# Two-layer transformer with self-attention, cross-attention and a gated feed-forward

A Trainium2 kernel in Tile, and a series of changes to it. Each change is traced through the code, then its result is given.

The kernel walks a list of units: in each layer, five groups of four heads of self-attention for every batch, then the same of cross-attention for every batch, then a feed-forward unit for every batch. `main` scores one key chunk at a time on the tensor engine, subtracts the row maximum held in `u.mrow`, takes `Exp` on the scalar engine and, one chunk late through `flush`, multiplies by the values and adds into `u.o`. Beside it, `give` hands out groups of maxima for coming units, and `steps` runs norms, projections and loads from the queues in `chains` against a clock of rounds. `Pace` keeps a model of engine times and picks one of eight PSUM banks for each new tile; a bank counts as taken from `Pace.give` until a reader is seen or `unread` frees it. The code fixes the order in which instructions are issued, and tracked dependencies between tiles supply the waits between engines.

## The inputs

The reference program's inputs, by name, type and shape:

~~~text
x: float32 [4, 512, 320]
ctx_768: float32 [4, 1601, 192]
L0_xattn_n1_g: float32 [320]
L0_xattn_n1_b: float32 [320]
L0_xattn_q1: float32 [320, 320]
L0_xattn_k1: float32 [320, 320]
L0_xattn_v1: float32 [320, 320]
L0_xattn_o1_w: float32 [320, 320]
L0_xattn_o1_b: float32 [320]
L0_xattn_n2_g: float32 [320]
L0_xattn_n2_b: float32 [320]
L0_xattn_q2: float32 [320, 320]
L0_xattn_k2: float32 [192, 320]
L0_xattn_v2: float32 [192, 320]
L0_xattn_o2_w: float32 [320, 320]
L0_xattn_o2_b: float32 [320]
L0_xattn_n3_g: float32 [320]
L0_xattn_n3_b: float32 [320]
L0_xattn_ff_w1: float32 [320, 2560]
L0_xattn_ff_b1: float32 [2560]
L0_xattn_ff_w2: float32 [1280, 320]
L0_xattn_ff_b2: float32 [320]
L1_xattn_n1_g: float32 [320]
L1_xattn_n1_b: float32 [320]
L1_xattn_q1: float32 [320, 320]
L1_xattn_k1: float32 [320, 320]
L1_xattn_v1: float32 [320, 320]
L1_xattn_o1_w: float32 [320, 320]
L1_xattn_o1_b: float32 [320]
L1_xattn_n2_g: float32 [320]
L1_xattn_n2_b: float32 [320]
L1_xattn_q2: float32 [320, 320]
L1_xattn_k2: float32 [192, 320]
L1_xattn_v2: float32 [192, 320]
L1_xattn_o2_w: float32 [320, 320]
L1_xattn_o2_b: float32 [320]
L1_xattn_n3_g: float32 [320]
L1_xattn_n3_b: float32 [320]
L1_xattn_ff_w1: float32 [320, 2560]
L1_xattn_ff_b1: float32 [2560]
L1_xattn_ff_w2: float32 [1280, 320]
L1_xattn_ff_b2: float32 [320]
~~~

## The kernel

This version passes the check below. Parts that the changes do not touch are left out, as marked.

~~~python
from collections import deque
from contextlib import ExitStack
import concourse.bass as bass
import concourse.tile as tile
from concourse import mybir
from concourse.masks import make_identity
from concourse._compat import with_exitstack
F32 = mybir.dt.float32
F32R = mybir.dt.float32r
I32 = mybir.dt.int32
AF = mybir.ActivationFunctionType
ALU = mybir.AluOpType
AX = mybir.AxisListType
PSUM = bass.MemoryType.PSUM
B, N, D = 4, 512, 320
S2, CTX = 1601, 192
H, DH = 20, 16
FF = 4 * D
L = 2
EPS = 1e-5
P = 128
NQ = N // P
G, HG = 5, 4
GD = HG * DH
SLOT = 32
GT = GD // SLOT
VW = DH + 1
NC2 = (S2 + P - 1) // P
DK = [(0, 0, 112), (1, 112, 112), (2, 224, 96)]
CK = [(0, 0, 96), (1, 96, 96)]
KB = CTX // 32
QT = (NC2 - 1) * 32
TAIL = S2 - 4 * QT
PIECE = (QT + 32) // 4
NHC = FF // P
AHEAD = 8
PARTS = [(0, 2 * HG), (2 * HG, H)]
FK = [(0, 0, P), (1, P, P)]
REST = D - 2 * P
NAMES = (
    "n1_g n1_b q1 k1 v1 o1_w o1_b n2_g n2_b q2 k2 v2 o2_w o2_b n3_g n3_b ff_w1 ff_b1 ff_w2 ff_b2"
).split()
class Pace:
    def __init__(self):
        self.at = {"PE": 0.0, "ACT": 0.0, "DVE": 0.0}
        self.free = [i * 1e-6 for i in range(8)]
        self.ready = [0.0] * 8
        self.bank_of = {}
        self.tiles = {}
        self.mode = None
        self.opens = {}
    def first(self):
        i = min(range(8), key=lambda i: self.free[i])
        assert self.free[i] < 1e8, self.bank_of
        return i
    def give(self, i, t):
        self.bank_of = {n: k for n, k in self.bank_of.items() if k != i}
        self.bank_of[t.tensor.name] = i
        self.opens[i] = self.free[i]
        self.free[i] = 1e9
    def unread(self, t):
        b = self.bank_of[t.tensor.name]
        self.free[b] = self.ready[b]
    def see(self, r):
        i = r.ins
        kind = type(i).__name__
        banks = {self.bank_of.get(x.bass_ap.tensor.name) for x in list(i.ins) + list(i.outs) if hasattr(x, "bass_ap")}
        banks.discard(None)
        sizes = []
        for x in list(i.outs) + list(i.ins):
            if hasattr(x, "bass_ap"):
                n = 1
                for _, k in list(x.ap)[1:]:
                    n *= k
                sizes.append(n)
        if kind == "InstMatmult":
            (b,) = banks
            mode = tuple(i.tile_size or (P, P))
            if mode != self.mode:
                self.at["PE"] = max([self.at["PE"], *self.tiles.values()]) + 0.25
                self.tiles, self.mode = {}, mode
            pos = tuple(i.tile_position or (0, 0))
            self.at["PE"] = max(self.at["PE"], self.opens.get(b, 0.0) + 0.1)
            one = i.ins[0].dtype == F32R
            cost = max(sizes[0] * (1 if one else 4) / 2280, 0.06)
            self.tiles[pos] = max(self.tiles.get(pos, 0.0), self.at["PE"]) + cost
            self.ready[b] = self.tiles[pos]
            return r
        eng = "ACT" if "Activat" in str(i.engine) else "DVE"
        n = max(sizes)
        cost, more, late = (0.112 + n / 1400, 0.14, 0.1) if eng == "ACT" else (0.042 + n / 960, 0.12, 0.17)
        start = max([self.at[eng]] + [self.ready[b] + late for b in banks])
        self.at[eng] = start + cost
        for b in banks:
            self.free[b] = start + cost + more
        return r
def slices(n, k):
    out, at = [], 0
    for i in range(k):
        w = n // k + (i < n % k)
# ... lines 101 to 104 left out
def kernel_body(ctx: ExitStack, tc: tile.TileContext, x, context, ws, out):
    nc = tc.nc
    dma = nc.sync.dma_start
    const = ctx.enter_context(tc.tile_pool(name="const", bufs=1))
    wpool = ctx.enter_context(tc.tile_pool(name="weights", bufs=1))
    one = ctx.enter_context(tc.tile_pool(name="one", bufs=1))
    two = ctx.enter_context(tc.tile_pool(name="two", bufs=2))
    three = ctx.enter_context(tc.tile_pool(name="three", bufs=3))
    dram = ctx.enter_context(tc.tile_pool(name="dram", bufs=1, space=bass.MemoryType.DRAM))
    ps = ctx.enter_context(tc.tile_pool(name="ps", bufs=1, space=PSUM))
    pace_of = Pace()
    see = pace_of.see
    def bank(name, shape=(P, 512)):
        i = pace_of.first()
        t = ps.tile(list(shape), F32, tag=f"bank{i}", name=name)
        pace_of.give(i, t)
        return t
    ctx.enter_context(tc.manual_schedule())
    ident = const.tile([P, P], F32, name="ident")
    make_identity(nc, ident)
    mvs = [const.tile([P, 6, 2], F32, name=f"mv{i}") for i in range(2)]
    for mv in mvs:
        nc.gpsimd.memset(mv[:, NQ:], 1.0)
    columns_of = const.tile([P, NC2 * H * VW + SLOT - VW], F32, name="vals")
    nc.gpsimd.memset(columns_of, 1.0)
    vals = columns_of[:, : NC2 * H * VW].rearrange("p (c h w) -> p c h w", h=H, w=VW)
    nmax = [const.tile([P, (HG + 1) * NQ], F32, name=f"nmax{i}") for i in range(2)]
    for nm in nmax:
        nc.gpsimd.memset(nm[:, HG * NQ :], 0.0)
    kbuf = [const.tile([P, 4 * QT + P], F32, name=f"kT{i}") for i in range(4)]
    qbuf = [const.tile([P, 2, 2, N // 2], F32, name=f"q{i}") for i in range(5)]
    mrows = [const.tile([P, N], F32, name=f"m{i}") for i in range(2)]
    for m in mrows:
        nc.gpsimd.memset(m, 0.0)
    units_of = const.tile([P, P], F32, name="units")
    nc.gpsimd.memset(units_of, 1.0)
    fill = qbuf[3][:, 0].rearrange("p e n -> p (e n)")
    see(nc.vector.memset(fill, 1.0))
    W3 = 3 * 112
    xrows = [const.tile([P, NQ * D + W3 - D], F32, name=f"x{b}") for b in range(B)]
    for xr in xrows:
        nc.gpsimd.memset(xr[:, NQ * D :], 0.0)
    xs = [xr[:, : NQ * D].rearrange("p (t d) -> p t d", d=D) for xr in xrows]
    loaded = {}
    def load_x(b):
        src = x[b].rearrange("(c p) d -> p c d", p=P)
        def part(t):
            dma(out=xs[b][:, t], in_=src[:, t])
            loaded[b] = clock["round"] if t == NQ - 1 else 1 << 30
        return [lambda t=t: part(t) for t in range(NQ)]
    wself = wpool.tile([P, 9 * D], F32, name="wself")
    wq1, wk1, wv1 = (wself[:, i * 3 * D : (i + 1) * 3 * D].rearrange("p (k d) -> p k d", d=D) for i in range(3))
    wo = wpool.tile([P, 3, D], F32, name="wo")
    w1 = wpool.tile([P, 2, 2 * FF], F32, name="w1")
# ... lines 159 to 163 left out
    w1r = wpool.tile([P, FF], F32, name="w1r")
    w2 = wpool.tile([P, NHC, D], F32, name="w2")
# ... lines 166 to 173 left out
    own = const.tile([P, 7, N], F32, name="pr")
# ... lines 175 to 180 left out
    def place():
        these = places[at_place["kind"]]
        at_place["i"] = (at_place["i"] + 1) % len(these)
        return these[at_place["i"]]
    b1 = wpool.tile([P, 2 * NHC], F32, name="b1")
    brow = [wpool.tile([P, D], F32, name=f"brow{i}") for i in range(2)]
    lng = [wpool.tile([P, 3], F32, name=f"lng{i}") for i in range(3)]
    lnb = [wpool.tile([P, 3], F32, name=f"lnb{i}") for i in range(3)]
    loads = deque()
    def now(fs):
        for f in fs:
            f()
    def load_rows(t, w, chunks):
        return [lambda k=k, at=at, n=n: dma(out=t[:n, k, :], in_=w[at : at + n, :]) for k, at, n in chunks]
    def load_columns(t, v, chunks):
        with nc.allow_non_contiguous_dma(reason="a vector's elements go to partitions"):
            for k, at, n in chunks:
                dma(out=t[:n, k : k + 1], in_=v[at : at + n].rearrange("(p o) -> p o", o=1))
    def load_row(t, v):
        dma(out=t, in_=v.rearrange("(o d) -> o d", o=1).to_broadcast([P, D]))
    def load_bias(l, i):
        if i > 2:
            l, i = l + 1, i - 3
        if l < L:
            load_row(brow[(3 * l + i) % 2], ws[l][("o1_b", "o2_b", "ff_b2")[i]])
    def load_norm(l, i):
        for t, v in ((lng[i], ws[l][f"n{i + 1}_g"]), (lnb[i], ws[l][f"n{i + 1}_b"])):
            load_columns(t, v, FK if i == 2 else DK)
            if i == 2:
                for half in range(2):
                    load_columns(t[half * REST :], v, [(2, 2 * P, REST)])
    def load_self(l):
        return [lambda: load_norm(l, 0)] + [
            f for t, n in ((wq1, "q1"), (wk1, "k1"), (wv1, "v1")) for f in load_rows(t, ws[l][n], DK)
        ]
    def load_out(l, name):
        return load_rows(wo, ws[l][name], DK)
    def load_cross(l):
        def quarter(t, n, i):
            dma(out=t[i * 32 : (i + 1) * 32], in_=ws[l][n].rearrange("(k p) d -> p k d", p=32))
# ... lines 221 to 226 left out
    def load_ff(l):
        def small():
            load_norm(l, 2)
            with nc.allow_non_contiguous_dma(reason="a vector's elements go to partitions"):
                dma(out=b1, in_=ws[l]["ff_b1"].rearrange("(c p) -> p c", p=P))
        return [small]
    def load_first(l):
        def last_rows(half):
            dma(
                out=w1r[half * REST : (half + 1) * REST, :],
                in_=ws[l]["ff_w1"][2 * P :, half * FF : (half + 1) * FF],
            )
# ... lines 239 to 249 left out
    class Unit:
        def __init__(self, l, kind, b, g):
            self.l, self.kind, self.b, self.g = l, kind, b, g
            self.cross = kind == "cross"
            self.nkeys = S2 if self.cross else N
            self.nch = (self.nkeys + P - 1) // P
            self.cols = [c * P for c in range(self.nch)]
            if self.cross:
                self.cols = [c % 4 * QT + c // 4 * P for c in range(self.nch - 1)] + [4 * QT]
            self.keyed = False
            self.slots = []
            self.kwhen = self.qwhen = None
            self.vmade = [0, 0]
            self.made = {"q": 0, "k": 0, "kv": 0}
            self.scored = 0
            self.valued = 0
            self.steps = 2 * self.nch if kind != "ff" else 2 * NHC + NQ
            self.before = self.other = None
            self.early = False
            self.own = {}
            self.pairs = self.hT = self.q = self.kvT = None
    units = []
    for l in range(L):
        for kind in ("self", "cross"):
            for b in range(B):
                for g in range(G):
                    units.append(Unit(l, kind, b, g))
        for b in range(B):
            units.append(Unit(l, "ff", b, 0))
    at = 0
# ... lines 280 to 284 left out
    for i, u in enumerate(attn):
        u.n = i
        u.before = attn[i - 1] if i else None
        u.m = (i % (2 * B * G)) % (B * G)
        u.early = u.cross and u.m == 0
        if u.cross:
            u.kT, u.k0 = kbuf[(1, 2, 0, 3)[u.m % 4]], 0
            u.other = attn[i - (6 if u.m == 1 else 3 if u.m == 2 else 4)] if u.m else None
        else:
            part = u.m % 4 if u.m < B * G - 1 else 0
            u.kT, u.k0 = (kbuf[0], part * N) if part < 3 else (kbuf[2], 0)
            u.other = attn[i - 3] if u.m == B * G - 1 else attn[i - 4] if u.m > 3 or u.m == 3 and u.l else None
        u.qbuf = qbuf[4 if u.early else i % 4]
        u.mrow = mrows[i % 2]
    chains = {n: deque() for n in ("divide", "over", "project", "slots", "norm", "context", "early", "proj", "values")}
    clock = {"round": 0, "credit": 0.0, "lights": 0, "slots": 0, "tiles": None}
    ALIKE = ("project", "early", "proj", "values")
    LIGHT = 0.01
    stage = [0] * B
    start = {"on": True}
    def step_bank(shape, name):
        return bank(name, shape)
    def warm(n):
        ps = step_bank([P, 512], "wps")
        for _ in range(n):
            see(nc.tensor.matmul(ps[:, : 4 * P], lhsT=ident, rhs=fill, start=True, stop=True))
        pace_of.unread(ps)
    def yes():
        return True
    def add(chain, cost, f, due, ready=yes, soon=yes):
        chains[chain].append((cost if isinstance(cost, tuple) else (cost,), due, ready, soon, f))
    def late_by(n):
        if clock["tiles"] is None or sum(chains[n][0][0]) < 0.1:
            return 0
        return 0 if (n in ALIKE) == clock["tiles"] else 3
    def pick():
        heads = [
            (q[0][1] + late_by(n), n)
            for n, q in chains.items()
            if q and q[0][2]() and q[0][3]() and (q[0][0][0] != LIGHT or clock["lights"])
        ]
        return min(heads)[1] if heads else None
    def run(chain):
        costs, _, ready, _, f = chains[chain].popleft()
        assert ready(), chain
        f()
        clock["credit"] -= sum(costs)
    def pace():
        todo = []
        for q in chains.values():
            due = 1 << 30
            for costs, d, *_ in reversed(q):
                due = min(due, d)
                todo.append((due, sum(costs)))
        most = total = 0.0
        for due, cost in sorted(todo):
            total += cost
            most = max(most, total / max(1, due - clock["round"]))
        return most
    def next_cost():
        name = pick()
        return None if name is None else sum(chains[name][0][0])
    def tick():
        clock["round"] += 1
        clock["credit"] = max(-2.0, min(4.0, clock["credit"] + pace()))
    def steps(beside, lights=1):
        tick()
        clock["lights"], clock["slots"] = lights, 4
        clock["tiles"] = True if beside is None else None
        done = 0
        while True:
            name = pick()
            if name is None:
                break
            cost = sum(chains[name][0][0])
            if cost >= 0.1:
                share = (2.2, 1.1) if beside else (9.0, 9.0) if beside is False else (0.5, 0.75, 1.5)
                least = cost * share[done] if done < len(share) else 3.0
                if clock["credit"] < (3.0 if beside is False else least):
                    break
                done += 1
                if clock["tiles"] is not None:
                    clock["tiles"] = name in ALIKE
            run(name)
            if cost == LIGHT:
                clock["lights"] -= 1
            clock["slots"] -= name == "slots"
        clock["tiles"] = None
    def until(test, name):
        while not test():
            assert chains[name], name
            run(name)
    def guess_root(var):
        a, h, y = (two.tile([P, 3, 3], F32, tag=f"root{i}", name=f"root{i}")[:, :, :2] for i in range(3))
        z = two.tile([P, 6], F32, tag="root3", name="root3").rearrange("p (a b) -> p a b", b=2)
        see(nc.vector.tensor_scalar(a, var, EPS, None, ALU.add))
        see(nc.vector.tensor_scalar(
            z.bitcast(I32), a.bitcast(I32), 1, None, ALU.logical_shift_right
        ))
        see(nc.vector.tensor_scalar(y.bitcast(I32), z.bitcast(I32), -1, 0x5F3759DF, ALU.mult, ALU.add))
        eng = nc.vector if start["on"] else nc.gpsimd
        eng.tensor_scalar(h, a, -0.5, None, ALU.mult)
        return h, y, z
    def better_root(h, y, z):
        eng = nc.vector if start["on"] else nc.gpsimd
        eng.tensor_tensor(z, y, y, ALU.mult)
        eng.tensor_tensor(z, z, h, ALU.mult)
        if start["on"]:
            eng.scalar_tensor_tensor(y, z, 1.5, y, ALU.add, ALU.mult)
            return
        eng.tensor_scalar(z, z, 1.5, None, ALU.add)
        eng.tensor_tensor(y, y, z, ALU.mult)
    hn_used = []
    readers = []
    def may_overwrite():
        return len(readers) < 2 or readers[-2]()
    def add_norm(l, b, i, put, done, due):
        xb = xs[b]
        s = {}
        def stats(t):
            if t == 0:
                hn_used.append(b)
                mvs.reverse()
                s["mv"] = mvs[0]
            st = three.tile([P, 6], F32, tag="st6", name="st6")
            see(nc.vector.bn_stats(st, xb[:, t, :]))
            see(nc.vector.bn_aggr(s["mv"][:, t, :], st))
        def root(step):
            if step == 0:
                s["root"] = guess_root(s["mv"][:, :, 1])
                s["rstd"] = [s["root"][1][:, t // 2, t % 2 : t % 2 + 1] for t in range(NQ)]
            for _ in range(step + 1):
                better_root(*s["root"])
            s["round"] = clock["round"]
        def normalise(t):
            if t == 0:
                s["hn"] = one.tile([P, NQ, D + REST], F32, tag="hn", name="hn")
                s["apart"] = i < 2 and not start["on"]
            if i < 2 and not start["on"]:
                apart = s["hn"][:, t, : 3 * (W3 // 3 + 1)].rearrange("p (k n) -> p k n", k=3)[:, :, : W3 // 3]
                see(nc.vector.tensor_scalar(
                    apart, xrows[b][:, t * D : t * D + W3],
                    s["mv"][:, t, 0:1], s["rstd"][t], ALU.subtract, ALU.mult,
                ))
                s["round"] = clock["round"]
                return
            for to, at, n in ((0, 0, D), (D, D - REST, REST))[: 1 + i // 2]:
                see(nc.vector.tensor_scalar(
                    s["hn"][:, t, to : to + n], xb[:, t, at : at + n],
                    s["mv"][:, t, 0:1], s["rstd"][t], ALU.subtract, ALU.mult,
                ))
            s["round"] = clock["round"]
        def turn(k, at, n):
            if k == 0:
                s["hT"] = two.tile([P, 3, N], F32, tag="hT", name="hT")
                readers.append(done)
            ps = step_bank([P, N], "hps")
            n += REST if n == REST else 0
            for t in range(NQ):
                to = at + (k if s["apart"] else 0)
                see(nc.tensor.transpose(ps[:n, t * P : (t + 1) * P], s["hn"][:, t, to : to + n], ident))
            if start["on"] and k == 1:
                see(nc.vector.tensor_scalar(
                    s["hT"][:n, k, :], ps[:n, :],
                    lng[i][:n, k : k + 1], lnb[i][:n, k : k + 1], ALU.mult, ALU.add,
                ))
            else:
                see(nc.scalar.activation(
                    s["hT"][:n, k, :], ps[:n, :], AF.Identity,
                    bias=lnb[i][:n, k : k + 1], scale=lng[i][:n, k : k + 1],
                ))
            for t in () if start["on"] else ((0,), (1,), (2, 3))[k]:
                nc.gpsimd.tensor_tensor(xb[:, t, :], xb[:, t, :], brow[(3 * l + i) % 2], ALU.add)
            if k == 2:
                hn_used.pop()
                put(s["hT"])
        for t in range(NQ):
            add(
                "norm", LIGHT, lambda t=t: stats(t), due - 22 + t,
                (lambda: stage[b] == 3 * l + i and not hn_used and b in loaded) if t == 0 else yes,
                (lambda: b == 0 or clock["round"] >= loaded[b] + 5) if t == 0 else yes,
            )
        for step in range(2):
            add(
                "norm", 0.0 if step else LIGHT, lambda step=step: root(step), due - 18 + step, yes,
                (lambda: clock["round"] > s["round"]) if step else yes,
            )
        for t in range(NQ):
            add(
                "norm", LIGHT, lambda t=t: normalise(t), due - 13 + t, yes,
                (lambda: clock["round"] >= s["round"] + 1) if t == 0 else yes,
            )
        for k, at, n in (DK if i < 2 else FK + [(2, 2 * P, REST)]):
            add(
                "norm", 0.58, lambda k=k, at=at, n=n: turn(k, at, n), due - 6 + 2 * k,
                may_overwrite if k == 0 else yes, lambda: clock["round"] >= s["round"] + 1,
            )
    CGRP = [(c0, min(2, NC2 - c0)) for c0 in range(0, NC2, 2)]
    ctx_in = {}
    def load_context(b, i):
# ... lines 485 to 493 left out
        if rows % P:
            see(nc.vector.memset(t[rows % P // SLOT * SLOT :, full, :], 0.0))
            dma(out=t[: rows % P, full, :], in_=context[b, (c0 + full) * P : S2, :])
        ctx_in[b, i] = t, clock["round"]
    saved = [dram.tile([P, KB, QT + 32], F32, name=f"ctxT{b}") for b in range(B)]
    saved_tail = [dram.tile([CK[0][2], 2, TAIL], F32, name=f"tail{b}") for b in range(B)]
    outs_of = [dram.tile([G, P, N], F32, name=f"outs{b}") for b in range(B)]
    one_over = [dram.tile([H, N], F32, name=f"over{b}") for b in range(B)]
    def add_context(l, b, put, due, free):
        s = {}
        def tiles():
            s["cT"] = one.tile([P, KB, QT + 32], F32, tag="ctxT", name="ctxT")
            s["tail"] = one.tile([CK[0][2], 2, TAIL], F32, tag="tail", name="tail")
        def later(n):
            return lambda: clock["round"] >= s["round"] + n
        def load(k):
            if k == 0:
                tiles()
                dma(out=s["tail"], in_=saved_tail[b])
            dma(out=s["cT"][:, k : k + 2, :], in_=saved[b][:, k : k + 2, :])
            s["round"] = clock["round"]
        def save(k):
            dma(out=saved[b][:, k, :], in_=s["cT"][:, k, :])
            s["round"] = clock["round"]
        if l:
            for k in range(0, KB, 2):
                add("context", 0.0, lambda k=k: load(k), due - 14 + k, free if k == 0 else yes, later(2) if k else yes)
            add("context", 0.0, lambda: put(s), due - 2, yes, later(4))
            return
        def turn(i):
            if i == 0:
                tiles()
            c0, n = CGRP[i]
            t, _ = ctx_in.pop((b, i))
            for c in range(n):
                at = (c0 + c) * 32
                see(nc.vector.transpose(s["cT"][:, :, at : at + 32], t[:, c, :]))
            if i + 2 < len(CGRP):
                load_context(b, i + 2)
            if i + 1 == len(CGRP):
                s["last"] = t
        def tail():
            ps = step_bank([P, 2, P], "cps")
            for k, at, w in CK:
                see(nc.tensor.transpose(ps[:w, k, :TAIL], s["last"][:TAIL, 0, at : at + w], ident[:TAIL, :TAIL]))
            w = CK[0][2]
            see(nc.scalar.copy(s["tail"], ps[:w, :, :TAIL]))
# ... lines 541 to 551 left out
    def lead(u):
        if u.i == 0:
            return 0
        return units[u.i - (AHEAD - 1 if u.early else 2 if u.m == 0 else 1)].start
    def tiles_of(n):
        return [(f, min(SLOT, n - f)) for f in range(0, n, SLOT)]
    held = {"open": 0}
    def split(x, high):
        eng = nc.vector if start["on"] else nc.gpsimd
        eng.tensor_scalar(high.bitcast(F32R), x, 1.0, None, ALU.mult)
        eng.tensor_tensor(x, x, high, ALU.subtract)
    def rows_of(t, s):
        return t.rearrange("(r s) n -> s r n", s=2)[s]
# ... lines 565 to 567 left out
    def room(kind):
        n = asked[kind] - 2
        return n < 0 or len(sent[kind]) > n and clock["round"] >= sent[kind][n] + 3
    def empty(kind, left):
        while len(groups[kind]) > left:
            g = groups[kind].popleft()
            while g:
                g.popleft()()
    def stages(kind="stage"):
# ... lines 577 to 583 left out
        else:
            t = two.tile([P, 2, N // 2], F32, tag="stage", name="stage")
        return [t[:, e] for e in range(2)] + [t]
    def slots_soon(us, fs, name, kind="stage"):
        fs = list(fs)
        done = fs.pop()
        def last():
            done()
            sent[kind].append(clock["round"])
            for u in us:
                setattr(u, name, -9 if start["on"] else clock["round"])
# ... lines 595 to 602 left out
    def ready_at(r):
        return lambda: clock["slots"] > 0 and clock["round"] >= r
# ... lines 605 to 623 left out
            def free():
                return last is None or last.made["kv" if last.cross else "k"] == G and last.vmade[1] == last.nch
            if u.cross and not u.early:
                add_context(u.l, u.b, lambda s: u.own.update(kv=s["cT"], tail=s["tail"]), keys_due - 3 * apart - 2, free)
            def hold_context():
                until(lambda: "kv" in u.own, "context")
                u.kvT = u.own["kv"]
            def hold():
                until(lambda: "h" in u.own, "norm")
                u.hT = u.own["h"]
                if not u.cross:
                    u.kvT = u.own["h"]
# ... lines 636 to 741 left out
        def unread():
            return u.n < 4 or u.early or attn[u.n - 4].scored == attn[u.n - 4].nch
        def free():
            return all(v.other is None or v.other.scored == v.other.nch for v in mates or [u])
        def add_queries():
            if u.g == 0 and u.cross:
                add(chain, 0.0, hold, due - 4, yes, lambda: "h" in u.own)
            for part in range(parts):
                add(chain, (0.05 + 0.427 / parts,) * 3, lambda part=part: queries(part), units[u.i - 4].start if u.early else due - 2, unread)
# ... lines 751 to 764 left out
        def values(i, c):
            h0, h1 = PARTS[i]
            w = (h1 - h0) * DH
            ps = step_bank([P, 512], "vps")
            r = TAIL if u.cross else P
            source = u.own["tail"] if u.cross else u.kvT
            at = 0 if u.cross else c * P
            for k, _, n in tail_k:
                for f, m in tiles_of(r):
                    see(nc.tensor.matmul(
                        ps[f : f + m, :w],
                        lhsT=source[:n, k, at + f : at + f + m],
                        rhs=wv[:n, k, h0 * DH : h1 * DH],
                        start=(k == 0),
                        stop=(k == len(tail_k) - 1),
                    ))
            see(nc.scalar.copy(vals[:r, c, h0:h1, 0:DH], ps[:r, :w].rearrange("p (h d) -> p h d", d=DH)))
            u.vmade[i] += 1
# ... lines 783 to 804 left out
            def free(c, user=user):
                return u.kvT is not None and (user is None or user.valued > min(c, user.nch - 1))
# ... lines 807 to 816 left out
    def max_pairs(u):
# ... lines 818 to 822 left out
        u.pm = two.tile([P, NQ, HG, ns], F32, tag="pm", name="pm") if ns > 1 else None
        def passes(heads, outs, t, keys):
            def one_pass(e):
                for j, out in zip(heads, outs):
# ... lines 827 to 841 left out
            def reduce():
                for j, ps in zip(heads, pss):
                    see(nc.vector.tensor_reduce(to[:, j : j + 1], ps, AX.X, ALU.max, negate=(ns == 1)))
# ... lines 845 to 856 left out
            def reduce():
                for j, ps in zip(heads, pss):
                    see(nc.vector.tensor_reduce(
                        u.pm[:, :, j, full], ps[:, : NQ * w].rearrange("p (t w) -> p t w", w=w), AX.X, ALU.max
                    ))
# ... lines 862 to 869 left out
        return pairs
    def max_reduce(u):
        if u.pm is not None:
            see(nc.vector.tensor_reduce(
                u.nm.rearrange("p (j t) -> p t j", t=NQ), u.pm, AX.X, ALU.max, negate=True
            ))
    def max_end(u):
        room = two.tile([P, SLOT + 2 * NQ], F32, tag="nm2", name="nm2")
        both = room[:, :SLOT]
        turned = two.tile([P, SLOT], F32, tag="turned", name="turned")
        high, low = (both.rearrange("p (j e t) -> p e j t", j=HG, e=2)[:, e] for e in range(2))
        nm = u.nm.rearrange("p (j t) -> p j t", t=NQ)
        apart = room.rearrange("p (j e t) -> p e j t", j=HG + 1, e=2)[:, 0]
        see(nc.vector.tensor_scalar(apart.bitcast(F32R), u.nmax, 1.0, None, ALU.mult))
        see(nc.vector.tensor_tensor(low, nm, high, ALU.subtract))
        see(nc.vector.transpose(turned, both))
        to = u.mrow.rearrange("(n s) (t i r) -> s i n t r", s=DH, t=NQ, r=SLOT)[0]
        for i in range(P // SLOT):
            queue = (nc.sync, nc.scalar)[i % 2] if start["on"] else nc.sync
            queue.dma_start(out=to[i], in_=turned[i * SLOT : (i + 1) * SLOT, :])
    def add_finish(u):
        now = clock["round"]
        def turn():
            dma(out=outs_of[u.b][u.g], in_=u.o)
            if u.g == G - 1:
                divide()
        def divide():
            s = {"round": clock["round"]}
            room = one.tile([P, N], F32, tag="oturn", name="oturn")
            w = N // 4
            rows = outs_of[u.b].rearrange("g (j s) n -> (g j) s n", s=SLOT)
            def then(n, f, cost=0.0, ready=yes):
                def g():
                    f()
                    s["round"] = clock["round"]
                add("over", cost, g, now - 20, ready, lambda: clock["round"] >= s["round"] + n)
            def load(k, at, n):
                if k == 0:
                    held["open"] += 1
                    s["aT"] = one.tile([P, 3, N], F32, tag="aT", name="aT")
                dma(out=s["aT"][:n, k, :], in_=rows[at // DH : (at + n) // DH, :DH, :])
            def times(k, n):
                nc.gpsimd.tensor_tensor(s["aT"][:n, k, :], s["aT"][:n, k, :], room[:n], ALU.mult)
            def spread(k, at, n):
                dma(
# ... lines 915 to 921 left out
            for k, at, n in DK:
                then(1, lambda k=k, at=at, n=n: load(k, at, n), 0.0, (lambda: not held["open"]) if k == 0 else yes)
                if k == 0:
                    then(2, lambda: see(nc.vector.reciprocal(room[: 4 * H, :w], room[: 4 * H, :w])), LIGHT)
                    then(1, lambda: dma(out=each, in_=room[: 4 * H, :w]))
            for k, at, n in DK:
# ... lines 928 to 930 left out
        def project(aT, t, part):
            cols = slice(part * D // 2, (part + 1) * D // 2)
            ps = step_bank([P, 512], "ops")
            for k, at, n in DK:
                for f, m in tiles_of(P):
# ... lines 936 to 941 left out
                    ))
            see(nc.vector.tensor_tensor(xs[u.b][:, t, cols], ps[:, : D // 2], xs[u.b][:, t, cols], ALU.add))
        def end(aT):
            now = clock["round"]
            for t in range(NQ):
                for part in range(2):
                    add(
                        "project", (0.317,) * 3, lambda t=t, part=part: project(aT, t, part),
                        now + 6 + u.nch * t + u.nch // 2 * part, yes, lambda: clock["round"] >= now + 3,
                    )
            add("project", 0.0, done, now + 6 + u.nch * NQ)
        def done():
            held["open"] -= 1
            after(u)
        add("divide", 0.0, turn, now - 20, yes, lambda: clock["round"] >= now + 3)
    late = []
    def flush():
        for f in late:
            f()
        late.clear()
    def round_of(scores, maxima):
        todo = [f() for f in scores] + [f() for f in maxima]
        for i in range(max((len(passes) for passes, _ in todo), default=0)):
            for passes, _ in todo:
                if i < len(passes):
                    passes[i]()
        for _, then in todo:
            then()
    def main(u, give, nxt):
        pr = {}
        if at_place["kind"] != u.kind:
            at_place.update(kind=u.kind, i=min(at_place["i"], len(mine) - 1))
        def score(c, j):
            r = min(P, u.nkeys - c * P)
            rows = slice(j * SLOT, (j + 1) * SLOT)
            st = bank("st")
            keys = u.kT[rows, u.k0 + u.cols[c] : u.k0 + u.cols[c] + r].bitcast(F32R)
            def product(e):
                see(nc.tensor.matmul(st[:r, :], lhsT=keys, rhs=u.q[rows, :, e].bitcast(F32R), start=(e == 0), stop=False))
            def less_maximum():
                see(nc.tensor.matmul(
                    st[:r, :],
                    lhsT=units_of[rows, :r].bitcast(F32R),
                    rhs=u.mrow[rows, :].bitcast(F32R),
                    start=False,
                    stop=True,
                ))
            def exponential():
                p = place()
                see(nc.scalar.activation(p[:r], st[:r], AF.Exp))
                pr[c, j] = p
            return [lambda: product(0), lambda: product(1), less_maximum], exponential
        last = nxt is None or nxt.kind == "ff"
        def values(c):
            if u.g in (0, 2):
                until(lambda: units[u.i - u.g].vmade[u.g // 2] > c, "values")
            ps = bank("av")
            r = min(P, u.nkeys - c * P)
            for j in range(HG):
                head = (c * H + u.g * HG + j) * VW
                see(nc.tensor.matmul(
                    ps[j * SLOT : (j + 1) * SLOT, :],
                    lhsT=columns_of[:r, head : head + SLOT],
                    rhs=pr.pop((c, j))[:r, :],
                    start=True,
                    stop=True,
                ))
            u.valued = c + 1
            if c == 0:
                u.o = three.tile([P, N], F32, tag="o", name="o")
                see((nc.vector.tensor_copy if last else nc.scalar.copy)(u.o, ps))
            elif last:
                see(nc.vector.tensor_tensor(u.o, ps, u.o, ALU.add))
            else:
                vo = place()
                see(nc.scalar.copy(vo, ps))
                nc.gpsimd.tensor_tensor(u.o, u.o, vo, ALU.add)
            if u.valued == u.nch:
                add_finish(u)
        for c in range(u.nch):
            extra = []
            if last:
                round_of([lambda j=j: score(c, j) for j in range(HG)], [])
                tick()
            else:
                for odd in range(2):
                    if odd:
                        tick()
                    pair, rounds = give(2 * c + odd)
                    extra += rounds
                    round_of([lambda j=j: score(c, j) for j in ((2, 3) if odd else (0, 1))], pair)
            u.scored = c + 1
            if extra:
                round_of([], extra[0])
            flush()
            late.append(lambda c=c: values(c))
            steps(None, 1 if extra or c == u.nch - 1 else 3)
            for i, e in enumerate(extra[1:]):
                if i and next_cost() is not None:
                    run(pick())
                round_of([], e)
            if not last and c == u.nch - 3:
                max_reduce(nxt)
                max_end(nxt)
            if loads:
                loads.popleft()()
    ff_read = []
    norms = deque(u for u in units if u.g == 0)
    def add_norms(i):
        while norms and norms[0].i <= i + (1 if norms[0].kind == "ff" else AHEAD + 1 if norms[0].early else 6):
            u = norms.popleft()
            if u.kind == "ff":
                add_norm(u.l, u.b, 2, lambda t, u=u: setattr(u, "hT", t), lambda u=u: u in ff_read, u.start - 4)
            else:
                def done(u=u):
                    return u.made["q"] == G and (u.cross or u.made["k"] == G and u.vmade[1] == u.nch)
                due = lead(u) - 10
                add_norm(u.l, u.b, int(u.cross), lambda t, u=u: u.own.update(h=t), done, due)
    def ff_main(u, give, nxt):
        done = 0
        def beside(room, n):
            nonlocal done
            if room:
                for extra in give(done, True)[1]:
                    round_of([], extra)
            done += n
            if done == u.steps - 1 and nxt is not None and nxt.kind != "ff":
                max_reduce(nxt)
                max_end(nxt)
            steps(True)
            for _ in range(n - 1):
                steps(False)
        hc = one.tile([P, 5, N], F32, tag="ctxT", name="hid")
        hid = [hc[:, i, :] for i in range(5)]
        def full(c, pss, ahead):
            for i, ps in enumerate(pss):
                for k, at, n in FK:
                    see(nc.tensor.matmul(
                        ps,
                        lhsT=w1[:, k, i * FF + c * P : i * FF + (c + 1) * P],
                        rhs=u.hT[:, k, :],
                        start=ahead and k == 0,
                        stop=not ahead and k == 1,
                    ))
        def rests(c, pss, ahead):
            for e in range(2):
                for i, ps in enumerate(pss[e]):
                    rows = slice(i * REST, (i + 1) * REST)
                    see(nc.tensor.matmul(
                        ps,
                        lhsT=w1r[rows, (c + e) * P : (c + e + 1) * P],
                        rhs=u.hT[rows, 2, :],
                        start=ahead,
                        stop=not ahead,
                    ))
        def gate(c, pss):
            gl = mine[5 + c % 2]
            see(nc.scalar.activation(gl, pss[1], AF.Gelu, bias=b1[:, NHC + c : NHC + c + 1]))
            if c >= len(hid):
                hid.append(mine[c - 5])
            see(nc.vector.scalar_tensor_tensor(hid[c], pss[0], b1[:, c : c + 1], gl, ALU.add, ALU.mult))
        def banks():
            return [[bank("fps"), bank("fps")] for e in range(2)]
        pss = None
        for c in range(0, NHC, 2):
            ahead = pss is not None
            if not ahead:
                beside(True, 2)
# ... lines 1110 to 1138 left out
    EARLY = 7
# ... lines 1140 to 1163 left out
    def left(v):
        return sum(map(len, v.pairs))
    def at_hand(v):
        return not (v.qwhen is None or v.kwhen is None) and clock["round"] >= max(v.qwhen, v.kwhen) + 3
# ... lines 1168 to 1173 left out
    def giver(u):
# ... lines 1175 to 1184 left out
        last = clock["round"]
        def give(h, alone=False):
            nonlocal owed, last
            rounds = []
            went = clock["round"] - last if alone else 1
            last = clock["round"]
            total = 0
            most = 0.0
            urgent = None
            for v in coming:
                if v not in ahead:
                    total += v.steps
                    continue
                total += left(v)
                rest = v.start - (7 if alone else 4) - clock["round"]
                if rest > 0:
                    most = max(most, (total - rest * (not alone)) / (2 * rest))
                if left(v) and (rest == 1 or alone and rest < 1):
                    urgent = urgent or v
                    owed = max(owed, 1.0 if alone and rest > -4 else (left(v) + 1) // 2)
            owed += most * went if total else 0.0
            while owed >= 1.0 and any(left(v) for v in ahead) and not (alone and rounds and rest > -4):
                hand = [v for v in ahead if left(v) and all(v.pairs) and at_hand(v)]
                v = hand[0] if hand else next(v for v in ahead if left(v))
                if not hand and v.start - 4 - clock["round"] > 1:
                    break
                if u.kind == "self" and ahead[-1].early and urgent is None:
                    v = ahead[-1]
                    if v not in hand:
                        break
                at_once(v)
                rounds.append([f for q in v.pairs if q for f in q.popleft()])
                owed -= 1.0
            owed = min(owed, 2.0)
            for v in ahead:
                mine = v.pairs[h % 2]
                if mine and not alone and at_hand(v):
                    return mine.popleft(), rounds
            return [], rounds
# ... lines 1224 to 1273 left out
_INS = ["x", "ctx_768"] + [f"L{l}_xattn_{n}" for l in range(L) for n in NAMES]
def kernel(**inputs):
# ... lines 1276 to 1282 left out
    for name in _INS:
        a = _np.ascontiguousarray(inputs[name])
        arrays[f"in_{name}_dram"] = a
        args[name] = nc.dram_tensor(
            f"in_{name}_dram", a.shape, _mybir.dt.from_np(a.dtype), kind="ExternalInput"
        ).ap()
    y = nc.dram_tensor("out_0_dram", (B, N, D), F32, kind="ExternalOutput").ap()
# ... lines 1290 to 1295 left out
~~~

## The check

Each version is built for the chip and then run in the instruction-level simulator with its race detector on. The run must end, and the outputs must be finite and agree with the reference within bounds. A version can fail by a data race (a PSUM bank conflict among them), a semaphore race, a deadlock, NaN or inf, wrong values, a read of memory that it has not written, or a refusal by the build. The simulator fills memory that was never written with NaN and refuses most reads of bytes that still belong to an earlier tile. Tile gives a tile its slot at its first write; tiles of one tag take their slots in the order in which the code first writes them, while other ready work may be reordered; a deadlock over slots is found when the kernel is built.

## Change 1, to the kernel above

~~~diff
--- before.py
+++ after.py
@@ -88,7 +88,9 @@
             return r
         eng = "ACT" if "Activat" in str(i.engine) else "DVE"
         n = max(sizes)
-        cost, more, late = (0.112 + n / 1400, 0.14, 0.1) if eng == "ACT" else (0.042 + n / 960, 0.12, 0.17)
+        cost, more, late = (0.112 + n / 1400, 0.16, 0.1) if eng == "ACT" else (0.065 + n / 960, 0.16, 0.17)
+        if eng == "DVE" and not banks:
+            cost = 0.13 + n / 5900 if "Transpose" in kind else 0.18 + n / 960
         start = max([self.at[eng]] + [self.ready[b] + late for b in banks])
         self.at[eng] = start + cost
         for b in banks:
@@ -1033,14 +1035,19 @@
             u.scored = c + 1
             if extra:
                 round_of([], extra[0])
+            ends = not last and c == u.nch - 3
+            early = ends and not any(nxt.pairs)
             flush()
+            if early:
+                max_reduce(nxt)
+                max_end(nxt)
             late.append(lambda c=c: values(c))
             steps(None, 1 if extra or c == u.nch - 1 else 3)
             for i, e in enumerate(extra[1:]):
                 if i and next_cost() is not None:
                     run(pick())
                 round_of([], e)
-            if not last and c == u.nch - 3:
+            if ends and not early:
                 max_reduce(nxt)
                 max_end(nxt)
             if loads:
~~~

The change alters the costs by which `Pace` orders the PSUM banks, and moves `max_reduce(nxt)` and `max_end(nxt)` ahead of `steps` when `nxt.pairs` is empty. Two things are to be checked: whether `first` still returns only banks whose earlier tile has had its last read issued, and whether every pass that fills `nxt.pm` and `nxt.nm`, those in `extra[1:]` included, precedes `max_reduce(nxt)`.

`Pace.give` puts `free[i]` at 1e9, and `see` lowers it when an ACT or DVE reader is issued; `first` demands less than 1e8. The new constants move only the finite number, so a bank awaiting its read still cannot be picked.

The `give` of `main` pops groups of maxima into `rounds` before any is issued. Of a self unit's eight groups, three calls return one each and `owed` (0.5, then 1.17) takes a round of two; three remain. The second call at `c == u.nch - 3` has five ticks left, so `rest == 1` and `owed` rises to at least `(3 + 1) // 2`: two rounds enter `extra` and both queues are empty. `extra[0]` is issued, `extra[1]` waits behind `steps`, and `early` is true.

With `u.pm` None, `max_end` reads all 20 columns of `u.nmax`. The memset covers columns 16 to 19; those that `extra[1]` reduces come later. On the first use of an `nmax` buffer they have not been written.

Verdict: it reads memory that it has not written, or goes out of bounds.

Result: the version read memory that it had not written, or went out of bounds.

~~~text
RuntimeError: Attempt to read data for sbuf tensor nmax1_89 (id: 11) accessed memory that's partially uninitialized
~~~

## Change 2, to the kernel above

~~~diff
--- before.py
+++ after.py
@@ -267,7 +267,7 @@
             self.before = self.other = None
             self.early = False
             self.own = {}
-            self.pairs = self.hT = self.q = self.kvT = None
+            self.pairs = self.hT = self.q = self.kvT = self.o = self.av = None
     units = []
     for l in range(L):
         for kind in ("self", "cross"):
@@ -995,7 +995,10 @@
         def values(c):
             if u.g in (0, 2):
                 until(lambda: units[u.i - u.g].vmade[u.g // 2] > c, "values")
-            ps = bank("av")
+            more = not last and u.cross and c % 2 == 0 and c + 1 < u.nch
+            begin = u.av is None
+            ps = bank("av") if begin else u.av
+            u.av = ps if more else None
             r = min(P, u.nkeys - c * P)
             for j in range(HG):
                 head = (c * H + u.g * HG + j) * VW
@@ -1003,11 +1006,13 @@
                     ps[j * SLOT : (j + 1) * SLOT, :],
                     lhsT=columns_of[:r, head : head + SLOT],
                     rhs=pr.pop((c, j))[:r, :],
-                    start=True,
-                    stop=True,
+                    start=begin,
+                    stop=not more,
                 ))
             u.valued = c + 1
-            if c == 0:
+            if more:
+                return
+            if u.o is None:
                 u.o = three.tile([P, N], F32, tag="o", name="o")
                 see((nc.vector.tensor_copy if last else nc.scalar.copy)(u.o, ps))
             elif last:
~~~

The change lets `values` sum two key chunks of a cross unit in one `av` bank before adding them to `u.o`. Two things are to be checked: whether each `start=begin` matmul clears only the quadrant of its own head, so that the other heads' sums survive, and whether `bank` always finds a free bank while `u.av` stays open across the next chunk's rounds.

Head `j` writes `ps[j * SLOT : (j + 1) * SLOT, :]`, 32 partitions by 512 fp32 columns: one quadrant of a 2 KiB bank. The Trainium skill (PSUM — Partial Sum Buffer) says that a `first_mm` matmul clears the bits of its bank only on the quadrants it writes. Four starts thus clear four separate regions, and at odd `c` each head adds onto its own sum. With `nch` 13, `more` holds for c = 0, 2, ..., 10; chunk 12 opens and closes its own bank, so all 13 chunks reach `u.o` and the last call reaches `add_finish`.

An even `values(c)` runs in the `flush` of chunk c + 1, its partner in that of c + 2. Until the copy its bank stays at 1e9. A self unit counts 8 groups of maxima for 16 columns, and a cross unit 26 for 48 banks of 512 keys and 4 of tails: two heads, two banks each. A round holds two `st` banks and one group, or two groups: 4 banks, 5 of 8 with `u.av`. `round_of` issues their reads in `then()` before it returns, so `first` finds a bank.

Verdict: it passes the check.

Result: the version passed the check.

## Change 3, to the kernel above

This one passes the check and is taken as given; later changes start from it.

~~~diff
--- before.py
+++ after.py
@@ -959,12 +959,16 @@
         for f in late:
             f()
         late.clear()
-    def round_of(scores, maxima):
+    def round_of(scores, maxima, turn=False):
         todo = [f() for f in scores] + [f() for f in maxima]
-        for i in range(max((len(passes) for passes, _ in todo), default=0)):
-            for passes, _ in todo:
-                if i < len(passes):
-                    passes[i]()
+        if len(todo) == 3 and turn and [len(p) for p, _ in todo] == [3, 3, 2]:
+            for j, i in [(0, 0), (1, 0), (0, 1), (1, 1), (2, 0), (2, 1), (0, 2), (1, 2)]:
+                todo[j][0][i]()
+        else:
+            for i in range(max((len(passes) for passes, _ in todo), default=0)):
+                for passes, _ in todo:
+                    if i < len(passes):
+                        passes[i]()
         for _, then in todo:
             then()
     def main(u, give, nxt):
~~~

## Change 4, on top of change 3

~~~diff
--- before.py
+++ after.py
@@ -88,7 +88,9 @@
             return r
         eng = "ACT" if "Activat" in str(i.engine) else "DVE"
         n = max(sizes)
-        cost, more, late = (0.112 + n / 1400, 0.14, 0.1) if eng == "ACT" else (0.042 + n / 960, 0.12, 0.17)
+        cost, more, late = (0.112 + n / 1400, 0.16, 0.1) if eng == "ACT" else (0.065 + n / 960, 0.16, 0.17)
+        if eng == "DVE" and not banks:
+            cost = 0.13 + n / 5900 if "Transpose" in kind else 0.18 + n / 960
         start = max([self.at[eng]] + [self.ready[b] + late for b in banks])
         self.at[eng] = start + cost
         for b in banks:
@@ -297,7 +299,7 @@
         u.qbuf = qbuf[4 if u.early else i % 4]
         u.mrow = mrows[i % 2]
     chains = {n: deque() for n in ("divide", "over", "project", "slots", "norm", "context", "early", "proj", "values")}
-    clock = {"round": 0, "credit": 0.0, "lights": 0, "slots": 0, "tiles": None}
+    clock = {"round": 0, "credit": 0.0, "lights": 0, "slots": 0, "tiles": None, "beside": True}
     ALIKE = ("project", "early", "proj", "values")
     LIGHT = 0.01
     stage = [0] * B
@@ -317,11 +319,11 @@
         if clock["tiles"] is None or sum(chains[n][0][0]) < 0.1:
             return 0
         return 0 if (n in ALIKE) == clock["tiles"] else 3
-    def pick():
+    def pick(heavy=True):
         heads = [
             (q[0][1] + late_by(n), n)
             for n, q in chains.items()
-            if q and q[0][2]() and q[0][3]() and (q[0][0][0] != LIGHT or clock["lights"])
+            if q and (heavy or sum(q[0][0]) < 0.1) and q[0][2]() and q[0][3]() and (q[0][0][0] != LIGHT or clock["lights"] > 0 and (clock["beside"] or q[0][1] <= clock["round"] + 0))
         ]
         return min(heads)[1] if heads else None
     def run(chain):
@@ -352,8 +354,10 @@
         clock["lights"], clock["slots"] = lights, 4
         clock["tiles"] = True if beside is None else None
         done = 0
+        clock["beside"] = beside is not None
+        heavy = True
         while True:
-            name = pick()
+            name = pick(heavy)
             if name is None:
                 break
             cost = sum(chains[name][0][0])
@@ -361,8 +365,12 @@
                 share = (2.2, 1.1) if beside else (9.0, 9.0) if beside is False else (0.5, 0.75, 1.5)
                 least = cost * share[done] if done < len(share) else 3.0
                 if clock["credit"] < (3.0 if beside is False else least):
-                    break
+                    if beside is not None:
+                        break
+                    heavy = False
+                    continue
                 done += 1
+                clock["beside"] = True
                 if clock["tiles"] is not None:
                     clock["tiles"] = name in ALIKE
             run(name)
@@ -370,6 +378,7 @@
                 clock["lights"] -= 1
             clock["slots"] -= name == "slots"
         clock["tiles"] = None
+        clock["beside"] = True
     def until(test, name):
         while not test():
             assert chains[name], name
@@ -406,9 +415,27 @@
                 hn_used.append(b)
                 mvs.reverse()
                 s["mv"] = mvs[0]
-            st = three.tile([P, 6], F32, tag="st6", name="st6")
-            see(nc.vector.bn_stats(st, xb[:, t, :]))
-            see(nc.vector.bn_aggr(s["mv"][:, t, :], st))
+            if start["on"]:
+                st = three.tile([P, 6], F32, tag="st6", name="st6")
+                see(nc.vector.bn_stats(st, xb[:, t, :]))
+                see(nc.vector.bn_aggr(s["mv"][:, t, :], st))
+                return
+            if t == 0:
+                s["st"] = two.tile([P, NQ, 6], F32, tag="st24", name="st24")
+            see(nc.vector.bn_stats(s["st"][:, t, :], xb[:, t, :]))
+        def join():
+            st, mv = s["st"], s["mv"]
+            apart = two.tile([P, NQ], F32, tag="apart", name="apart")
+            mean, var = mv[:, :NQ, 0], mv[:, :NQ, 1]
+            nc.gpsimd.tensor_tensor(apart, st[:, :, 1], st[:, :, 4], ALU.subtract)
+            nc.gpsimd.tensor_tensor(mean, st[:, :, 1], st[:, :, 4], ALU.add)
+            nc.gpsimd.tensor_tensor(var, st[:, :, 2], st[:, :, 5], ALU.add)
+            nc.gpsimd.tensor_tensor(apart, apart, apart, ALU.mult)
+            nc.gpsimd.tensor_scalar(mean, mean, 0.5, None, ALU.mult)
+            nc.gpsimd.tensor_scalar(apart, apart, 0.25, None, ALU.mult)
+            nc.gpsimd.tensor_scalar(var, var, 1.0 / D, None, ALU.mult)
+            nc.gpsimd.tensor_tensor(var, var, apart, ALU.add)
+            s["round"] = clock["round"]
         def root(step):
             if step == 0:
                 s["root"] = guess_root(s["mv"][:, :, 1])
@@ -460,18 +487,20 @@
                 put(s["hT"])
         for t in range(NQ):
             add(
-                "norm", LIGHT, lambda t=t: stats(t), due - 22 + t,
+                "norm", LIGHT, lambda t=t: stats(t), due - 28 + t,
                 (lambda: stage[b] == 3 * l + i and not hn_used and b in loaded) if t == 0 else yes,
                 (lambda: b == 0 or clock["round"] >= loaded[b] + 5) if t == 0 else yes,
             )
+        if not start["on"]:
+            add("norm", 0.0, join, due - 24)
         for step in range(2):
             add(
-                "norm", 0.0 if step else LIGHT, lambda step=step: root(step), due - 18 + step, yes,
-                (lambda: clock["round"] > s["round"]) if step else yes,
+                "norm", 0.0 if step else LIGHT, lambda step=step: root(step), due - 24 + step, yes,
+                (lambda: clock["round"] > s["round"]) if step or not start["on"] else yes,
             )
         for t in range(NQ):
             add(
-                "norm", LIGHT, lambda t=t: normalise(t), due - 13 + t, yes,
+                "norm", LIGHT, lambda t=t: normalise(t), due - 19 + t, yes,
                 (lambda: clock["round"] >= s["round"] + 1) if t == 0 else yes,
             )
         for k, at, n in (DK if i < 2 else FK + [(2, 2 * P, REST)]):
@@ -1033,7 +1062,7 @@
                         tick()
                     pair, rounds = give(2 * c + odd)
                     extra += rounds
-                    round_of([lambda j=j: score(c, j) for j in ((2, 3) if odd else (0, 1))], pair)
+                    round_of([lambda j=j: score(c, j) for j in ((2, 3) if odd else (0, 1))], pair, odd)
             u.scored = c + 1
             if extra:
                 round_of([], extra[0])
~~~

The change retunes `Pace`, lets `steps` pass over heavy work, moves the joining of norm statistics to GpSimd in `join`, and passes `odd` to `round_of`. Two things are to be checked: whether `join` leaves in `mv` the mean and variance that `bn_aggr` gave, and whether `start["on"]` has the same value when `add_norm` queues a norm as when its `stats` run.

`join` adds columns 1 and 4 of `st` and halves the sum for `mean`; `var` gets (column 2 + column 5) / 320 plus 0.25 times the squared difference of columns 1 and 4. If those columns are the means and the summed squared deviations of two halves of 160 elements, that is the merged mean and variance, so where `join` runs, `mv` holds what `bn_aggr` gave.

`if not start["on"]:` above `add("norm", 0.0, join, due - 24)` is tested when `add_norm` queues, the test in `stats` when it runs. `add_norms` pops units up to `i + 6`, so the startup call that queues unit 0 also queues unit 5, the first of `b` 1, without `join`. Its `stats(0)` waits for `not hn_used`, hence for unit 0's last `turn`, and for round `loaded[1] + 5`. With `start["on"]` off by then, it writes only `s["st"]`.

`mvs.reverse()` gave unit 0 `mv1` and gives this norm `mv0`. Next in the chain, `root(0)` has `guess_root` read `s["mv"][:, :, 1]`, six rows. The memset wrote rows 4 and 5; rows 0 to 3 of `mv0` are unwritten.

Verdict: it reads memory that it has not written, or goes out of bounds.

Result: the version read memory that it had not written, or went out of bounds.

~~~text
RuntimeError: Attempt to read data for sbuf tensor mv0_82 (id: 7) accessed memory that's partially uninitialized
~~~
